# A change to a kernel

A Trainium2 kernel in Tile. Each change is traced through the code before it is run; then its result is given, and at the end why.

## The inputs

From the reference program:

~~~python
kernel_name = 'mk_macaron_d1_jaxref_r8_0ca6c4'
~~~

The reference program's inputs, by name, type and shape:

~~~text
L0_attn_x: float32 [8, 512, 128]
L0_attn_Wq: float32 [128, 128]
L0_attn_bq: float32 [128]
L0_attn_Wk: float32 [128, 128]
L0_attn_bk: float32 [128]
L0_attn_Wv: float32 [128, 128]
L0_attn_bv: float32 [128]
L0_attn_gamma: float32 [128]
L0_attn_beta: float32 [128]
L0_ffn_ln_gamma: float32 [128]
L0_ffn_ln_beta: float32 [128]
L0_ffn_router_w: float32 [8, 128]
L0_ffn_gate_up_w: float32 [8, 768, 128]
L0_ffn_down_w: float32 [8, 128, 384]
L0_ffn_shared_gate_up_w: float32 [256, 128]
L0_ffn_shared_down_w: float32 [128, 128]
~~~

## The kernel

This version passes the check below. Lines that stand in the diff are not repeated here, as marked.

~~~python
from contextlib import ExitStack
import concourse.bass as bass
import concourse.tile as tile
from concourse import mybir
from concourse.masks import make_identity
from concourse._compat import with_exitstack
F32 = mybir.dt.float32
F16 = mybir.dt.float16
U32 = mybir.dt.uint32
I32 = mybir.dt.int32
AF = mybir.ActivationFunctionType
ALU = mybir.AluOpType
AX = mybir.AxisListType
P = 128
H = 128
NB = 8
W = 4
NE = 8
NF = 3
FF = NF * P
EW = 3 * FF
TOPK = 32
EPS = 1e-5
NEG_SLOPE = 0.01
TINY = 2.0**-126
TAKEN = -3.0e38
NG = 2
GB = NB // NG
GW = GB * W
GT = GW * P
NT = 2 * GT // P + NE - 1
NTP = (NT + 3) // 4 * 4
# ... lines 33 to 39 stand in the diff
@with_exitstack
def kernel_body(
    ctx: ExitStack,
    tc: tile.TileContext,
    x: bass.AP,
    wqkvT: bass.AP,
    bqk: bass.AP,
    bv: bass.AP,
    attn_gamma: bass.AP,
    attn_beta: bass.AP,
    ffn_gb: bass.AP,
    router_wT: bass.AP,
    expert_w: bass.AP,
    sh_gate_upT: bass.AP,
    sh_downT: bass.AP,
    out: bass.AP,
):
    nc = tc.nc
    x_t = x.rearrange("b (w p) h -> b p w h", p=P)
    out_t = out.rearrange("b (w p) h -> b p w h", p=P)
    const = ctx.enter_context(tc.tile_pool(name="const", bufs=1))
    wts = ctx.enter_context(tc.tile_pool(name="wts", bufs=1))
    xpool = ctx.enter_context(tc.tile_pool(name="xpool", bufs=NB))
    grp = ctx.enter_context(tc.tile_pool(name="grp", bufs=2))
    one = ctx.enter_context(tc.tile_pool(name="one", bufs=1))
    front = ctx.enter_context(tc.tile_pool(name="front", bufs=GB))
    attn = ctx.enter_context(tc.tile_pool(name="attn", bufs=GB))
    work = ctx.enter_context(tc.tile_pool(name="work", bufs=2))
    small = ctx.enter_context(tc.tile_pool(name="small", bufs=2 * GB))
    hid = ctx.enter_context(tc.tile_pool(name="hid", bufs=3))
    gat = ctx.enter_context(tc.tile_pool(name="gat", bufs=4))
    ps_gu = ctx.enter_context(tc.tile_pool(name="ps_gu", bufs=3, space=bass.MemoryType.PSUM))
    ps_t = ctx.enter_context(tc.tile_pool(name="ps_t", bufs=1, space=bass.MemoryType.PSUM))
    ps_y = ctx.enter_context(tc.tile_pool(name="ps_y", bufs=1, space=bass.MemoryType.PSUM))
    ps_m = ctx.enter_context(tc.tile_pool(name="ps_m", bufs=3, space=bass.MemoryType.PSUM))
    dram = ctx.enter_context(tc.tile_pool(name="dram", bufs=1, space=bass.MemoryType.DRAM))
    xs = [xpool.tile([P, W, H], F32, tag="x", name=f"x_{b}") for b in range(NB)]
    for b in range(GB):
        nc.sync.dma_start(xs[b], x_t[b])
    gb = const.tile([P, 2], F32, tag="gb", name="gb")
    nc.sync.dma_start(gb, ffn_gb)
    rwT = const.tile([P, NE], F32, tag="rwT", name="rwT")
    nc.sync.dma_start(rwT, router_wT)
    gus = wts.tile([P, 2, P], F32, tag="gus", name="gu_sh")
# ... lines 84 to 89 stand in the diff
    bv_sb = const.tile([P, 1, H], F32, tag="bv", name="bv_sb")
# ... lines 91 to 98 stand in the diff
        nc.sync.dma_start(bqk_sb, bqk)
        nc.sync.dma_start(bv_sb[:, 0, :], bv.to_broadcast([P, H]))
        nc.sync.dma_start(ga_sb[:, 0, :], attn_gamma.to_broadcast([P, H]))
        nc.sync.dma_start(be_sb[:, 0, :], attn_beta.to_broadcast([P, H]))
    ident = const.tile([P, P], F32, tag="ident", name="ident")
    make_identity(nc, ident)
    mhalf = const.tile([P, GW], F32, tag="mhalf", name="mhalf")
    nc.gpsimd.memset(mhalf, -0.5)
    ones = const.tile([P, P], F32, tag="ones", name="ones")
    nc.gpsimd.memset(ones, 1.0)
    before = const.tile([P, P], F32, tag="before", name="before")
    nc.gpsimd.memset(before, 1.0)
    nc.gpsimd.affine_select(
        before, before, [[1, P]], ALU.is_gt, 0.0, base=0, channel_multiplier=-1
    )
    tri = const.tile([P, NE, NE], F32, tag="tri", name="tri")
    nc.gpsimd.memset(tri, 1.0)
    nc.gpsimd.affine_select(
        tri, tri, [[1, NE], [-1, NE]], ALU.is_ge, 0.0, base=0, channel_multiplier=0
    )
    zero = const.tile([1, H], F32, tag="zero", name="zero")
    nc.gpsimd.memset(zero, 0.0)
    def iota(name, shape, pattern, base=0, channel_multiplier=0, dtype=F32):
        t = const.tile(shape, dtype, tag=name, name=name)
        nc.gpsimd.iota(
            t, pattern, base=base, channel_multiplier=channel_multiplier,
            allow_small_or_imprecise_dtypes=True,
        )
        return t
    rev8 = iota("rev8", [P, 1, NE], [[0, 1], [-1, NE]], base=NE)
    lane = iota("lane", [P, 1, P], [[0, 1], [1, P]])
    tno = iota("tno", [P, 1, NTP], [[0, 1], [1, NTP]])
    fills = iota("fills", [P, 1, GW], [[0, 1], [P, GW]])
    toks = const.tile([P, 2, GW, 1], F16, tag="toks", name="toks")
    for k in range(2):
        sign = 1 - 2 * k
        nc.gpsimd.iota(
            toks[:, k], [[sign * P, GW], [0, 1]], base=sign, channel_multiplier=sign,
            allow_small_or_imprecise_dtypes=True,
        )
    spare = iota("spare", [P, NTP], [[P, NTP]], base=1 + 2 * GT, channel_multiplier=1)
    PAD = GW // 2
    csum = []
    for i in range(2):
        t = const.tile([P, PAD + GW, NE], F32, tag=f"cs{i}", name=f"csum_{i}")
        nc.gpsimd.memset(t[:, 0:PAD, :], 0.0)
        csum.append(t)
    def stats(src, name):
        st = small.tile([P, W, 6], F32, tag="st", name=f"st{name}")
        mv = small.tile([P, W, 2], F32, tag="mv", name=f"mv{name}")
        for w in range(W):
            nc.vector.bn_stats(st[:, w, :], src[:, w, :])
        for w in range(W):
            nc.vector.bn_aggr(mv[:, w, :], st[:, w, :])
        return mv
    def scales(mv, name, factor=1.0, eps=EPS):
        ve = small.tile([P, W], F32, tag="ve", name=f"ve{name}")
        nc.gpsimd.tensor_scalar(ve, mv[:, :, 1], factor, eps, ALU.mult, ALU.add)
        rstd = small.tile([P, W], F32, tag="rstd", name=f"rstd{name}")
        nc.gpsimd.tensor_tensor(rstd, ve, mhalf[:, 0:W], ALU.pow)
        return rstd
    def shifts(mv, rstd, name):
        nb = small.tile([P, W], F32, tag="nb", name=f"nb{name}")
        nc.vector.scalar_tensor_tensor(nb, mv[:, :, 0], -1.0, rstd, ALU.mult, ALU.mult)
        return nb
    def normalize(dst, src, mv, rstd):
        for w in range(W):
            nc.vector.tensor_scalar(
                dst[:, w, :], src[:, w, :], mv[:, w, 0:1], rstd[:, w : w + 1],
                ALU.subtract, ALU.mult,
            )
    def normalize_act(dst, src, rstd, nb):
        for w in range(W):
            nc.scalar.activation(
                dst[:, w, :], src[:, w, :], AF.Identity,
                bias=nb[:, w : w + 1], scale=rstd[:, w : w + 1],
            )
    def transposed(src, name, n=W):
        tp = ps_m.tile([P, W, P], F32, tag="m", name=name)
        for w in range(n):
            nc.tensor.transpose(tp[:, w, :], src[:, w, :], ident)
        return tp
    routed = {}
    class Routing:
        pass
    def begin(key, g):
        r = routed[key, g] = Routing()
        r.rows = dram.tile([1 + GT, H], F32, tag=f"n{key}{g}", name=f"rows_{key}_{g}")
        r.ys = dram.tile([1 + 2 * GT + NTP * P, H], F32, tag=f"y{key}{g}", name=f"ys_{key}_{g}")
# ... lines 188 to 194 stand in the diff
        nm = f"_{key}_{b}"
        mv = stats(xb, nm)
# ... lines 197 to 211 stand in the diff
        for w in range(W):
            nc.tensor.matmul(lg[:, w, 0:NE], nT[:, w, :], rwT, start=True, stop=True)
# ... lines 214 to 219 stand in the diff
        pg = ps_m.tile([P, W, P], F32, tag="m", name=f"pgs_{key}_{b}")
        nc.tensor.matmul(pg, gus[:, 0, :], nT, start=True, stop=True)
        yield 0.6
        s = work.tile([P, W, P], F32, tag="ss", name=f"ss_{key}_{b}")
        nc.scalar.activation(s, pg, AF.Silu)
        pu = ps_m.tile([P, W, P], F32, tag="m", name=f"pus_{key}_{b}")
        nc.tensor.matmul(pu, gus[:, 1, :], nT, start=True, stop=True)
        yield 0.6
        nc.vector.tensor_tensor(s, pu, s, ALU.mult)
        yield 0.7
        ysh = ps_m.tile([P, W, H], F32, tag="m", name=f"ysh_{key}_{b}")
        for w in range(W):
            nc.tensor.matmul(ysh[:, w, :], s[:, w, :], dns, start=True, stop=True)
        yield 0.6
        nc.vector.tensor_tensor(xb, ysh, xb, ALU.add)
        yield 0.7
    def route(key, g):
        r = routed[key, g]
        lgs = r.lgs
        full = [P, GW, NE]
        def big(tag):
            return one.tile(full, F32, tag=tag, name=f"{tag}_{key}_{g}")
        def col(tag):
            return one.tile([P, GW, 1], F32, tag=tag, name=f"{tag}_{key}_{g}")
        mx, sm, m0, m1, i0 = (col(t) for t in ("mx", "sm", "m0", "m1", "i0"))
        pr, eq, o0, o1 = (big(t) for t in ("pr", "eq", "o0", "o1"))
        nc.vector.tensor_reduce(mx[:, :, 0], lgs, AX.X, ALU.max)
        yield 0.32
        nc.vector.tensor_tensor(pr, lgs, mx.to_broadcast(full), ALU.subtract)
        yield 0.32
        nc.scalar.activation(pr, pr, AF.Exp)
        nc.vector.tensor_reduce(sm[:, :, 0], pr, AX.X, ALU.add)
        yield 0.32
        nc.vector.reciprocal(sm, sm)
        yield 0.32
        nc.vector.tensor_tensor(pr, pr, sm.to_broadcast(full), ALU.mult)
        yield 0.32
        nc.vector.scalar_tensor_tensor(pr, pr, TINY, pr, ALU.is_ge, ALU.mult)
        yield 0.32
        def first(o, m):
            nc.vector.tensor_reduce(m[:, :, 0], pr, AX.X, ALU.max)
            yield 0.32
            nc.vector.tensor_tensor(eq, pr, m.to_broadcast(full), ALU.is_equal)
            yield 0.32
            nc.vector.tensor_tensor(eq, eq, rev8.to_broadcast(full), ALU.mult)
            yield 0.32
            nc.vector.tensor_reduce(i0[:, :, 0], eq, AX.X, ALU.max)
            yield 0.32
            nc.vector.tensor_tensor(
                o, rev8.to_broadcast(full), i0.to_broadcast(full), ALU.is_equal
            )
            yield 0.32
        yield from first(o0, m0)
# ... lines 273 to 278 stand in the diff
        yield 0.32
        nc.vector.tensor_copy(a[:, PAD:, :], own)
        yield 0.32
        step = 1
        while step < GW:
            nc.vector.tensor_tensor(
                c[:, PAD:, :], a[:, PAD:, :], a[:, PAD - step : PAD + GW - step, :], ALU.add
            )
            yield 0.32
            a, c = c, a
            step *= 2
        yield 1.0
        rank = ps_m.tile([P, W, P], F32, tag="m", name=f"rank_{key}_{g}")
        rank = rank.rearrange("p a b -> p (a b)")[:, 0 : (GW + 1) * NE]
# ... lines 293 to 298 stand in the diff
        nc.vector.tensor_copy(cnt[:, :, 0], rank[:, GW, :])
        yield 0.2
        nc.vector.tensor_tensor(
            cmp, cnt.to_broadcast([P, NE, GW]), fills.to_broadcast([P, NE, GW]), ALU.is_gt
        )
        yield 0.32
        tiles = one.tile([P, 1, NE], F32, tag="tiles", name=f"tiles_{key}_{g}")
        nc.vector.tensor_reduce(tiles[:, 0, :], cmp, AX.X, ALU.add)
        yield 0.32
        upto = one.tile([P, NE, NE], F32, tag="upto", name=f"upto_{key}_{g}")
        nc.vector.tensor_tensor(upto, tri, tiles.to_broadcast([P, NE, NE]), ALU.mult)
        yield 0.32
        end = one.tile([P, 1, NE], F32, tag="end", name=f"end_{key}_{g}")
        nc.vector.tensor_reduce(end[:, 0, :], upto, AX.X, ALU.add)
        yield 0.32
        base = one.tile([P, 1, NE], F32, tag="base", name=f"base_{key}_{g}")
        nc.vector.tensor_tensor(base, end, tiles, ALU.subtract)
        yield 0.2
        nc.vector.tensor_scalar(base, base, float(P), None, ALU.mult)
        yield 0.2
        at = big("at")
        nc.vector.tensor_tensor(at, rank[:, 0:GW, :], base.to_broadcast(full), ALU.add)
        yield 0.2
        posf = one.tile([P, 2, GW], F32, tag="posf", name=f"posf_{key}_{g}")
        for k, o in ((0, o0), (1, o1)):
            nc.vector.tensor_tensor(eq, o, at, ALU.mult)
            yield 0.32
            nc.vector.tensor_reduce(posf[:, k, :], eq, AX.X, ALU.add)
            yield 0.32
        pos = one.tile([P, 2 * GW, 1], U32, tag="pos", name=f"pos_{key}_{g}")
        nc.vector.tensor_copy(pos[:, :, 0], posf.rearrange("p k w -> p (k w)"))
        yield 0.2
        lo = one.tile([P, 2 * GW, 1], U32, tag="lo", name=f"lo_{key}_{g}")
        nc.vector.tensor_scalar(lo, pos, P - 1, None, ALU.bitwise_and)
        yield 0.32
        hi = one.tile([P, 2 * GW, 1], U32, tag="hi", name=f"hi_{key}_{g}")
        nc.vector.tensor_scalar(hi, pos, 7, None, ALU.logical_shift_right)
        yield 0.32
        hot = one.tile([P, 2 * GW, NTP], F16, tag="hot", name=f"hot_{key}_{g}")
        nc.vector.tensor_tensor(
            hot, tno.to_broadcast([P, 2 * GW, NTP]), hi.to_broadcast([P, 2 * GW, NTP]),
            ALU.is_equal,
        )
        yield 1.5
        for k in range(2):
            h = hot[:, k * GW : (k + 1) * GW, :]
            nc.vector.tensor_tensor(h, h, toks[:, k].to_broadcast([P, GW, NTP]), ALU.mult)
            yield 0.8
        inv = ps_m.tile([P, W, P], F32, tag="m", name=f"inv_{key}_{g}")
        inv = inv.rearrange("p a b -> p (a b)")[:, 0:NTP]
        part, all_lanes = 8, []
        for q in range(0, 2 * GW, part):
            lanes = gat.tile([P, part, P], F16, tag="lanes", name=f"lanes_{key}_{g}_{q}")
            nc.vector.tensor_tensor(
                lanes, lane.to_broadcast([P, part, P]),
                lo[:, q : q + part, :].to_broadcast([P, part, P]), ALU.is_equal,
            )
            all_lanes.append(lanes)
            yield 1.2
        yield 1.0
        for q, lanes in zip(range(0, 2 * GW, part), all_lanes):
            for j in range(part):
                i = q + j
                nc.tensor.matmul(
                    inv, lanes[:, j, :], hot[:, i, :], start=(i == 0), stop=(i == 2 * GW - 1)
                )
        r.src = grp.tile([P, NTP], U32, tag="src", name=f"src_{key}_{g}")
        signed = one.tile([P, NTP], F32, tag="signed", name=f"signed_{key}_{g}")
        nc.vector.tensor_copy(signed, inv)
        yield 0.2
        nc.vector.scalar_tensor_tensor(r.src, signed, -1.0, signed, ALU.mult, ALU.max)
        yield 0.2
        whose = one.tile([P, NTP, NE], F32, tag="whose", name=f"whose_{key}_{g}")
        nc.vector.tensor_tensor(
            whose, end.to_broadcast([P, NTP, NE]),
            tno.rearrange("p o t -> p t o").to_broadcast([P, NTP, NE]), ALU.is_le,
        )
        yield 0.5
        ex = one.tile([P, NTP], F32, tag="ex", name=f"ex_{key}_{g}")
        nc.vector.tensor_reduce(ex, whose, AX.X, ALU.add)
        yield 0.5
        r.off = grp.tile([P, NTP], I32, tag="off", name=f"off_{key}_{g}")
        nc.vector.tensor_scalar(r.off, ex, float(NE - 1), float(EW), ALU.min, ALU.mult)
        yield 0.32
        second = one.tile([P, NTP], F32, tag="second", name=f"second_{key}_{g}")
        nc.vector.tensor_scalar(second, signed, 0.0, float(GT), ALU.is_lt, ALU.mult)
        yield 0.2
        r.dst = grp.tile([P, NTP], U32, tag="dst", name=f"dst_{key}_{g}")
        nc.vector.tensor_tensor(second, second, r.src, ALU.add)
        yield 0.2
        nobody = one.tile([P, NTP], F32, tag="nobody", name=f"nobody_{key}_{g}")
        nc.vector.scalar_tensor_tensor(nobody, signed, 0.0, spare, ALU.is_equal, ALU.mult)
# ... lines 391 to 415 stand in the diff
                self.got[c][:, j, :], None, self.r.rows,
# ... lines 417 to 438 stand in the diff
            pu = ps_gu.tile([P, FF], F32, tag="gu", name=f"pu_{self.nm}_{t}")
            nc.tensor.matmul(pu, xT, ew[:, bass.ds(o + FF, FF)], start=True, stop=True)
            s = hid.tile([P, NF, P], F32, tag="s", name=f"s_{self.nm}_{t}")
            nc.scalar.activation(s.rearrange("p f t -> p (f t)"), pg, AF.Silu)
            self.hs[t], self.ps[t] = s, pu
        def mult(self, t):
            sf = self.hs[t].rearrange("p f t -> p (f t)")
            nc.vector.tensor_tensor(sf, self.ps.pop(t), sf, ALU.mult)
        def flip(self, t):
            s = self.hs[t]
            tp = ps_t.tile([P, NF, P], F32, tag="t", name=f"hTp_{self.nm}_{t}")
            for f in range(NF):
                nc.tensor.transpose(tp[:, f, :], s[:, f, :], ident)
            hT = hid.tile([P, NF, P], F32, tag="hT", name=f"hT_{self.nm}_{t}")
            nc.scalar.copy(hT, tp)
# ... lines 454 to 460 stand in the diff
                nc.tensor.matmul(
# ... lines 462 to 487 stand in the diff
    def combine(key, b):
        g, i = divmod(b, GB)
        r = routed[key, g]
        xb = xs[b]
        yg = r.yg[b]
        for w in range(W):
            for k in range(2):
                q = i * W + w
                nc.vector.scalar_tensor_tensor(
                    xb[:, w, :], yg[:, k, w, :], r.gates[:, k, q : q + 1], xb[:, w, :],
                    ALU.mult, ALU.add,
                )
            if w % 2:
                yield 1.4
    def attention(b):
        xb = xs[b]
        h = attn.tile([P, W, H], F32, tag="h", name=f"ha_{b}")
        mv = stats(xb, f"_a_{b}")
        yield 1.3
        rstd = scales(mv, f"_a_{b}")
        yield 0.2
        normalize_act(h, xb, rstd, shifts(mv, rstd, f"_a_{b}"))
        nc.gpsimd.tensor_tensor(xb, xb, be_sb.to_broadcast([P, W, H]), ALU.add)
        yield 0.5
        tp = transposed(h, f"hTp_{b}")
        yield 0.3
        hT = attn.tile([P, W, P], F32, tag="a0", name=f"haT_{b}")
        nc.scalar.copy(hT, tp)
        yield 0.3
        qkT, pqk = [], []
        for i, s in enumerate("qk"):
            pq = ps_m.tile([P, W, P], F32, tag="m", name=f"p{s}_{b}")
            nc.tensor.matmul(pq, wqkv[:, i, :], hT, start=True, stop=True)
            yield 0.4
            t = attn.tile([P, W, P], F32, tag=f"a{i + 1}", name=f"{s}T_{b}")
            nc.scalar.activation(t, pq, AF.Identity, bias=bqk_sb[:, i : i + 1])
            qkT.append(t)
        pv = ps_m.tile([P, W, H], F32, tag="m", name=f"pv_{b}")
        for w in range(W):
            nc.tensor.matmul(pv[:, w, :], hT[:, w, :], wqkv[:, 2, :], start=True, stop=True)
# ... lines 528 to 537 stand in the diff
        tk = attn.tile([P, W, P], F32, tag="a0", name=f"tk_{b}")
        src = sc
        for r in range(TOPK // 8):
            m8 = small.tile([P, W, 8], F32, tag="am8", name=f"am8_{b}_{r}")
            for w in range(W):
                nc.vector.max(m8[:, w, :], src[:, w, :])
            if r == 0:
                nm = small.tile([P, W], F32, tag="nm", name=f"nm_{b}")
                nc.vector.tensor_scalar(nm, m8[:, :, 0], -1.0, None, ALU.mult)
            yield 0.9
            for w in range(W):
                nc.vector.match_replace(tk[:, w, :], m8[:, w, :], src[:, w, :], TAKEN)
            src = tk
            yield 1.1
            if r == 0:
                for w in range(W):
                    nc.scalar.activation(
                        sc[:, w, :], sc[:, w, :], AF.Exp, bias=nm[:, w : w + 1]
# ... lines 556 to 566 stand in the diff
        po = ps_m.tile([P, W, H], F32, tag="m", name=f"po_{b}")
        for w in range(W):
            nc.tensor.matmul(po[:, w, :], pT[:, w, :], v[:, w, :], start=True, stop=True)
        yield 0.4
        o = attn.tile([P, W, H], F32, tag="a2", name=f"o_{b}")
        for w in range(W):
            nc.scalar.activation(o[:, w, :], po[:, w, :], AF.Copy, scale=rs[:, w, :])
        yield 0.4
        nc.vector.scalar_tensor_tensor(o, o, NEG_SLOPE, o, ALU.mult, ALU.max)
        yield 0.7
        nc.gpsimd.tensor_tensor(o, o, h, ALU.add)
        yield 0.3
        mv = stats(o, f"_o_{b}")
        yield 1.3
        rstd = scales(mv, f"_o_{b}")
        yield 0.2
        normalize_act(o, o, rstd, shifts(mv, rstd, f"_o_{b}"))
        yield 0.4
        nc.gpsimd.tensor_tensor(o, o, ga_sb.to_broadcast([P, W, H]), ALU.mult)
        yield 0.3
        nc.vector.tensor_tensor(xb, xb, o, ALU.add)
        yield 0.7
    def chain(*gens):
        for g in gens:
            yield from g
    def together(gens, lag=0, least=0.0):
        live, n = dict(enumerate(gens)), 0
        while live:
            spent = 0.0
            for i in list(live):
                if n >= i * lag:
                    try:
                        cost = next(live[i])
                    except StopIteration:
                        del live[i]
                        continue
                    spent += cost
                    yield cost
            n += 1
            if live and spent < least:
                yield least - spent
    class Beside:
        def __init__(self):
            self.gens, self.credit = [], 0.0
        def add(self, gen):
            self.gens.append(gen)
        def step(self):
            while self.gens:
                try:
                    return next(self.gens[0])
                except StopIteration:
                    self.gens.pop(0)
            return None
        def spend(self, us):
            self.credit += us
            while self.credit > 0:
                cost = self.step()
                if cost is None:
                    self.credit = 0.0
                    return
                self.credit -= cost
        def drain(self, until=lambda: False):
            while not until() and self.step() is not None:
                pass
            self.credit = 0.0
    def blocks(g):
        return range(g * GB, (g + 1) * GB)
    beside = Beside()
    def attend(g):
# ... lines 636 to 642 stand in the diff
        yield from route(1, g)
# ... lines 644 to 746 stand in the diff
    from concourse.bass_utils import run_bass_kernel_spmd
    a = {k: np.asarray(v) for k, v in inputs.items()}
    down = a["L0_ffn_down_w"].transpose(0, 2, 1).reshape(NE, NF, P, H).transpose(0, 2, 1, 3)
    arrays = {
        "x": a["L0_attn_x"],
        "wqkvT": np.stack([a["L0_attn_Wq"].T, a["L0_attn_Wk"].T, a["L0_attn_Wv"].T]),
        "bqk": np.stack([a["L0_attn_bq"], a["L0_attn_bk"]], axis=1),
        "bv": a["L0_attn_bv"][None],
        "attn_gamma": a["L0_attn_gamma"][None],
        "attn_beta": a["L0_attn_beta"][None],
        "ffn_gb": np.stack([a["L0_ffn_ln_gamma"], a["L0_ffn_ln_beta"]], axis=1),
        "router_wT": a["L0_ffn_router_w"].T,
        "expert_w": np.concatenate(
            [a["L0_ffn_gate_up_w"].transpose(0, 2, 1), down.reshape(NE, P, NF * H)], axis=2
        ),
        "sh_gate_upT": a["L0_ffn_shared_gate_up_w"].T,
        "sh_downT": a["L0_ffn_shared_down_w"].T,
    }
    arrays = {f"in_{k}": np.ascontiguousarray(v) for k, v in arrays.items()}
    nc = bacc.Bacc("TRN2", target_bir_lowering=False, num_devices=1)
    args = [
        nc.dram_tensor(k, v.shape, mybir.dt.from_np(v.dtype), kind="ExternalInput").ap()
        for k, v in arrays.items()
    ]
    out = nc.dram_tensor("out_x", a["L0_attn_x"].shape, F32, kind="ExternalOutput").ap()
    with tile.TileContext(nc) as tc:
        kernel_body(tc, *args, out)
    r = run_bass_kernel_spmd(nc, [arrays], core_ids=[0])
    return r.results[0]["out_x"]
~~~

## The check

Each version is built for the chip and then run in the instruction-level simulator with its race detector on. The run must end, and the outputs must be finite and agree with the reference within bounds. A version can fail by a data race, a semaphore race, a deadlock, NaN or inf, wrong values, a read of memory that it has not written, or a refusal by the build. The simulator fills memory that was never written with NaN and refuses most reads of bytes that still belong to an earlier tile. Tile gives a tile its slot at its first write; tiles of one tag take their slots in the order in which the code first writes them, while other ready work may be reordered; a deadlock over slots is found when the kernel is built.

## Change 1, to the kernel above

~~~diff
--- before.py
+++ after.py
@@ -33,7 +33,8 @@
 CH = 4
 LAG = 4
 LEAST = 1.5
-HEAD = 0.3
+HEAD = 1.5
+LANDING = 12.0
 AHEAD = 12
 LAST = 5
 BUDGET = (2.5, 4.2, 4.2, 2.5)
@@ -84,6 +85,8 @@
     nc.sync.dma_start(gus, sh_gate_upT.rearrange("h (c f) -> h c f", f=P))
     dns = wts.tile([P, H], F32, tag="dns", name="dn_sh")
     nc.sync.dma_start(dns, sh_downT)
+    for b in range(GB, NB):
+        nc.sync.dma_start(xs[b], x_t[b])
     ew = wts.tile([P, NE * EW], F32, tag="ew", name="ew")
     wqkv = const.tile([P, 3, H], F32, tag="wqkv", name="wqkv")
     bqk_sb = const.tile([P, 2], F32, tag="bqk", name="bqk_sb")
@@ -91,8 +94,6 @@
     ga_sb = const.tile([P, 1, H], F32, tag="ga", name="ga_sb")
     be_sb = const.tile([P, 1, H], F32, tag="be", name="be_sb")
     def load_rest():
-        for b in range(GB, NB):
-            nc.sync.dma_start(xs[b], x_t[b])
         for e in range(NE):
             nc.sync.dma_start(ew[:, e * EW : (e + 1) * EW], expert_w[e])
         nc.sync.dma_start(wqkv, wqkvT.rearrange("t h o -> h t o"))
@@ -188,7 +189,7 @@
         nc.sync.dma_start(r.rows[0:1, :], zero)
         r.lgs = grp.tile([P, GW, NE], F32, tag="lgs", name=f"lgs_{key}_{g}")
         r.nT, r.yg = {}, {}
-    def norm(key, b):
+    def norm(key, b, on_act=True):
         g, i = divmod(b, GB)
         r = routed[key, g]
         xb = xs[b]
@@ -197,15 +198,17 @@
         yield 1.3
         rstd = scales(mv, nm, 1.0 + EPS, EPS * EPS)
         yield 0.2
-        nb = shifts(mv, rstd, nm)
         n = front.tile([P, W, H], F32, tag="n1", name=f"n1_{key}_{b}")
-        normalize_act(n, xb, rstd, nb)
+        if on_act:
+            normalize_act(n, xb, rstd, shifts(mv, rstd, nm))
+        else:
+            normalize(n, xb, mv, rstd)
         rows_t = r.rows[1 : 1 + GT, :].rearrange("(b w p) h -> b p w h", p=P, w=W)
         nc.sync.dma_start(rows_t[i], n)
-        yield 1.0
+        yield 1.6
         tp = transposed(n, f"nTp_{key}_{b}")
         yield 0.2
-        nT = r.nT[b] = front.tile([P, W, P], F32, tag="nT", name=f"nT_{key}_{b}")
+        nT = r.nT[b] = front.tile([P, W, P], F32, tag="nT", bufs=2 * GB, name=f"nT_{key}_{b}")
         nc.scalar.activation(nT, tp, AF.Identity, bias=gb[:, 1:2], scale=gb[:, 0:1])
         yield 0.2
         lg = ps_m.tile([P, W, P], F32, tag="m", name=f"lg_{key}_{b}")
@@ -214,6 +217,30 @@
         yield 0.4
         nc.vector.tensor_copy(r.lgs[:, i * W : (i + 1) * W, :], lg[:, :, 0:NE])
         yield 0.3
+    def shared_early(key, b):
+        g = b // GB
+        xb, nT = xs[b], routed[key, g].nT[b]
+        pg = ps_m.tile([P, W, P], F32, tag="m", name=f"pgs_{key}_{b}")
+        nc.tensor.matmul(pg, gus[:, 0, :], nT, start=True, stop=True)
+        yield 0.6
+        s = work.tile([P, W, P], F32, tag="ss", name=f"ss_{key}_{b}")
+        nc.scalar.activation(s, pg, AF.Silu)
+        pu = ps_m.tile([P, W, P], F32, tag="m", name=f"pus_{key}_{b}")
+        nc.tensor.matmul(pu, gus[:, 1, :], nT, start=True, stop=True)
+        yield 0.6
+        u = work.tile([P, W, P], F32, tag="us", name=f"us_{key}_{b}")
+        nc.scalar.copy(u, pu)
+        yield 0.6
+        nc.gpsimd.tensor_tensor(s, u, s, ALU.mult)
+        yield 0.6
+        ysh = ps_m.tile([P, W, H], F32, tag="m", name=f"ysh_{key}_{b}")
+        for w in range(W):
+            nc.tensor.matmul(ysh[:, w, :], s[:, w, :], dns, start=True, stop=True)
+        yield 0.6
+        nc.scalar.copy(u, ysh)
+        yield 0.6
+        nc.gpsimd.tensor_tensor(xb, u, xb, ALU.add)
+        yield 0.6
     def shared(key, b):
         g = b // GB
         xb, nT = xs[b], routed[key, g].nT[b]
@@ -273,6 +300,10 @@
         nc.vector.scalar_tensor_tensor(pr, o0, -4.0, pr, ALU.mult, ALU.add)
         yield 0.32
         yield from first(o1, m1)
+        th = col("th")
+        r.gates = grp.tile([P, 2, GW], F32, tag="gates", name=f"gates_{key}_{g}")
+        nc.vector.tensor_tensor(th, m0, m1, ALU.subtract)
+        yield 0.2
         a, c = csum
         own = big("own")
         nc.vector.tensor_tensor(own, o0, o1, ALU.add)
@@ -293,6 +324,7 @@
         rank = rank.rearrange("p (w e) -> p w e", e=NE)
         nc.tensor.matmul(rank, ones, a[:, PAD - 1 :, :], start=True, stop=False)
         nc.tensor.matmul(rank[:, 0:GW, :], before, own, start=False, stop=True)
+        nc.scalar.activation(th, th, AF.Tanh, scale=0.5)
         yield 1.5
         cmp = one.tile([P, NE, GW], F32, tag="cmp", name=f"cmp_{key}_{g}")
         cnt = one.tile([P, NE, 1], F32, tag="cnt", name=f"cnt_{key}_{g}")
@@ -391,25 +423,26 @@
         yield 0.2
         nc.vector.tensor_tensor(r.dst, second, nobody, ALU.add)
         yield 0.2
-        th = col("th")
-        nc.vector.tensor_tensor(th, m0, m1, ALU.subtract)
-        yield 0.32
-        nc.scalar.activation(th, th, AF.Tanh, scale=0.5)
-        r.gates = grp.tile([P, 2, GW], F32, tag="gates", name=f"gates_{key}_{g}")
         nc.vector.tensor_scalar(r.gates[:, 0, :], th[:, :, 0], 0.25, 0.25, ALU.mult, ALU.add)
-        yield 0.32
+        yield 0.2
         nc.vector.tensor_scalar(r.gates[:, 1, :], th[:, :, 0], -0.25, 0.25, ALU.mult, ALU.add)
-        yield 0.32
+        yield 0.2
     last_put = []
     apart = const.tile([1, 1], F32, tag="apart", name="apart")
     class Experts:
         def __init__(self, key, g):
             self.r, self.nm = routed[key, g], f"{key}_{g}"
-            self.got, self.offs, self.hs, self.ps, self.ys = {}, {}, {}, {}, {}
+            self.got, self.offs, self.hs, self.ps = {}, {}, {}, {}
+            self.ys, self.yb = {}, {}
             self.group = f"ys_{key}_{g}"
+            sizes = [1, 1, 2] if (key, g) == (0, 0) else [CH]
+            while sum(sizes) < NT:
+                sizes.append(min(CH, NT - sum(sizes)))
+            self.chunks = [(sum(sizes[:c]), n) for c, n in enumerate(sizes)]
+            self.where = [(c, j) for c, n in enumerate(sizes) for j in range(n)]
         def fetch(self, t):
             last_put.clear()
-            c, j = divmod(t, CH)
+            c, j = self.where[t]
             if j == 0:
                 self.got[c] = gat.tile([P, CH, H], F32, tag="xg", name=f"xg_{self.nm}_{c}")
             nc.gpsimd.indirect_dma_start(
@@ -417,22 +450,23 @@
                 bass.IndirectOffsetOnAxis(ap=self.r.src[:, t : t + 1], axis=0),
             )
         def turn(self, c):
-            n = min(CH, NT - c * CH)
+            t0, n = self.chunks[c]
             tp = transposed(self.got[c], f"xTp_{self.nm}_{c}", n)
-            xT = gat.tile([P, CH, P], F32, tag="xT", name=f"xT_{self.nm}_{c}")
+            xT = gat.tile([P, CH, P], F32, tag="xT", bufs=3, name=f"xT_{self.nm}_{c}")
             nc.scalar.activation(
                 xT[:, 0:n, :], tp[:, 0:n, :], AF.Identity, bias=gb[:, 1:2], scale=gb[:, 0:1]
             )
             _, vals = nc.values_load_multi_w_load_instructions(
-                self.r.off[0:1, c * CH : c * CH + CH], engines=[mybir.EngineType.PE],
+                self.r.off[0:1, t0 : t0 + n], engines=[mybir.EngineType.PE],
                 min_val=0, max_val=(NE - 1) * EW,
                 skip_runtime_bounds_check_because="clamped to the last expert's offset",
             )
             for j in range(n):
-                self.offs[c * CH + j] = vals[j]
+                self.offs[t0 + j] = vals[j]
             self.got[c] = xT
         def up(self, t):
-            xT = self.got[t // CH][:, t % CH, :]
+            c, j = self.where[t]
+            xT = self.got[c][:, j, :]
             o = self.offs[t]
             pg = ps_gu.tile([P, FF], F32, tag="gu", name=f"pg_{self.nm}_{t}")
             nc.tensor.matmul(pg, xT, ew[:, bass.ds(o, FF)], start=True, stop=True)
@@ -454,7 +488,7 @@
             self.hs[t] = hT
         def down(self, t):
             hT, o = self.hs.pop(t), self.offs[t]
-            c, j = divmod(t, CH)
+            c, j = self.where[t]
             if j == 0:
                 self.ys[c] = ps_y.tile([P, CH, H], F32, tag="y", name=f"y_{self.nm}_{c}")
             for f in range(NF):
@@ -462,26 +496,36 @@
                     self.ys[c][:, j, :], hT[:, f, :], ew[:, bass.ds(o + 2 * FF + f * H, H)],
                     start=(f == 0), stop=(f == NF - 1),
                 )
-        def bring(self, c):
-            n = min(CH, NT - c * CH)
-            yb = gat.tile([P, CH, H], F32, tag="yb", name=f"yb_{self.nm}_{c}")
-            nc.scalar.copy(yb[:, 0:n, :], self.ys[c][:, 0:n, :])
-            self.ys[c] = yb
+        def bring(self, t):
+            c, j = self.where[t]
+            n = self.chunks[c][1]
+            if c == len(self.chunks) - 1:
+                a, b = j, j + 1
+            elif j == n - 1:
+                a, b = 0, n
+            else:
+                return []
+            if a == 0:
+                self.yb[c] = gat.tile(
+                    [P, CH, H], F32, tag="yb", bufs=3, name=f"yb_{self.nm}_{c}"
+                )
+            nc.scalar.copy(self.yb[c][:, a:b, :], self.ys[c][:, a:b, :])
+            return range(t - (b - a) + 1, t + 1)
         def put(self, t):
-            c, j = divmod(t, CH)
+            c, j = self.where[t]
             if last_put:
                 nc.gpsimd.memset(apart, 0.0)
             last_put.append(t)
             put = nc.gpsimd.indirect_dma_start(
                 self.r.ys, bass.IndirectOffsetOnAxis(ap=self.r.dst[:, t : t + 1], axis=0),
-                self.ys[c][:, j, :], None,
+                self.yb[c][:, j, :], None,
             ).ins
             tc.declare_no_dep(put, group=self.group, reason="rows of other tokens")
             tc.add_to_no_dep_group(self.group, put)
     def load(key, b):
         g, i = divmod(b, GB)
         r = routed[key, g]
-        yg = r.yg[b] = gat.tile([P, 2, W, H], F32, tag="yg", name=f"yg_{key}_{b}")
+        yg = r.yg[b] = gat.tile([P, 2, W, H], F32, tag="yg", bufs=3, name=f"yg_{key}_{b}")
         ys_t = r.ys[1 : 1 + 2 * GT, :].rearrange("(k b w p) h -> b k p w h", k=2, p=P, w=W)
         for k in range(2):
             nc.sync.dma_start(yg[:, k], ys_t[i, k])
@@ -528,10 +572,11 @@
         yield 0.4
         v = attn.tile([P, W, H], F32, tag="v", name=f"v_{b}")
         nc.vector.tensor_tensor(v, pv, bv_sb.to_broadcast([P, W, H]), ALU.add)
+        yield 0.7
         psc = ps_m.tile([P, W, P], F32, tag="m", name=f"psc_{b}")
         for w in range(W):
             nc.tensor.matmul(psc[:, w, :], qkT[0][:, w, :], qkT[1][:, w, :], start=True, stop=True)
-        yield 0.7
+        yield 0.4
         sc = attn.tile([P, W, P], F32, tag="sc", name=f"sc_{b}")
         nc.scalar.activation(sc, psc, AF.Copy, scale=float(H) ** -0.5)
         yield 0.3
@@ -556,11 +601,12 @@
                     )
         nc.vector.scalar_tensor_tensor(sc, tk, TAKEN, sc, ALU.is_equal, ALU.mult)
         yield 0.7
-        tp = transposed(sc, f"pTp_{b}")
         rs = small.tile([P, W, 1], F32, tag="rs", name=f"rs_{b}")
         nc.vector.tensor_reduce(rs[:, :, 0], sc, AX.X, ALU.add)
         nc.vector.reciprocal(rs, rs)
         yield 0.9
+        tp = transposed(sc, f"pTp_{b}")
+        yield 0.3
         pT = attn.tile([P, W, P], F32, tag="a1", name=f"pT_{b}")
         nc.scalar.copy(pT, tp)
         yield 0.3
@@ -636,7 +682,7 @@
         for b in blocks(g):
             load(0, b)
         begin(1, g)
-        yield 9.0
+        yield LANDING
         yield from together(
             (chain(combine(0, b), attention(b), norm(1, b)) for b in blocks(g)), LAG, LEAST
         )
@@ -644,103 +690,117 @@
     def finish(g):
         for b in blocks(g):
             load(1, b)
-        yield 6.0
+        yield LANDING
         for b in blocks(g):
             yield from combine(1, b)
             nc.sync.dma_start(out_t[b], xs[b])
+    def finish_last(g):
+        for b in blocks(g):
+            load(1, b)
+        r = routed[1, g]
+        for b in blocks(g):
+            xb, yg = xs[b], r.yg[b]
+            for w in range(W):
+                q = b % GB * W + w
+                nc.scalar.activation(
+                    yg[:, 1, w, :], yg[:, 1, w, :], AF.Copy, scale=r.gates[:, 1, q : q + 1]
+                )
+                nc.vector.scalar_tensor_tensor(
+                    xb[:, w, :], yg[:, 0, w, :], r.gates[:, 0, q : q + 1], xb[:, w, :],
+                    ALU.mult, ALU.add,
+                )
+            nc.gpsimd.tensor_tensor(xb, xb, yg[:, 1], ALU.add)
+            nc.sync.dma_start(out_t[b], xb)
+    fetchable = set()
     def ready(gen, stage):
         yield from gen
         fetchable.add(stage)
-    tc_guard = tc.manual_schedule()
-    with tc_guard:
-        for g in range(NG):
-            begin(0, g)
-        first = Beside()
-        first.add(together(norm(0, b) for b in blocks(0)))
-        first.drain()
-        load_rest()
-        fetchable = set()
-        nc.gpsimd.tensor_scalar(dns, dns, 0.5, None, ALU.mult)
-        other = Beside()
-        other.add(together((chain(shared(0, b), norm(0, b + GB)) for b in blocks(0)), 1))
-        other.add(together((shared(0, b) for b in blocks(1)), 1))
-        for cost in ready(route(0, 0), 0):
-            other.spend(cost * HEAD)
+    def rounds(gens, n):
+        for _ in range(n):
+            for g in gens:
+                next(g, None)
+    def stream():
         stages = [(0, 0), (0, 1), (1, 0), (1, 1)]
-        ex = []
         tiles = [(s, t) for s in range(len(stages)) for t in range(NT)]
-        asked = 0
-        def ask(n, upto):
-            nonlocal asked
-            while n and asked < min(upto, len(tiles)) and tiles[asked][0] in fetchable:
-                s, t = tiles[asked]
-                if s == len(ex):
-                    ex.append(Experts(*stages[s]))
-                ex[s].fetch(t)
-                asked += 1
-                n -= 1
-        def chunk_of(i):
-            s, t = tiles[i]
-            return s, t // CH
-        turned = set()
-        def turn(i):
-            if i < len(tiles) and chunk_of(i) not in turned:
-                s, c = chunk_of(i)
-                last = s * NT + min(NT, (c + 1) * CH)
-                if last <= asked:
-                    turned.add((s, c))
-                    ex[s].turn(c)
-        puts, brings = [], []
-        def put(n):
-            while n and puts:
-                s, t = puts.pop(0)
-                ex[s].put(t)
-                n -= 1
-        ask(AHEAD, AHEAD)
-        beside.gens = other.gens
-        beside.add(ready(route(0, 1), 1))
+        ex, turned, puts, asked = [], set(), [], 0
         for i in range(len(tiles) + 2):
             s, t = tiles[min(i, len(tiles) - 1)]
+            closing = t >= NT - 6
             if i < len(tiles):
                 if t == NT - LAST and s + 1 < len(stages):
                     beside.drain(lambda: s + 1 in fetchable)
-                ask(2, i + AHEAD)
+                n = AHEAD if i == 0 else 2
+                upto = i + (5 if closing else AHEAD)
+                while n and asked < min(upto, len(tiles)) and tiles[asked][0] in fetchable:
+                    u, v = tiles[asked]
+                    if u == len(ex):
+                        ex.append(Experts(*stages[u]))
+                    ex[u].fetch(v)
+                    asked += 1
+                    n -= 1
+            def turn(i):
+                if i < asked:
+                    u, v = tiles[i]
+                    c = ex[u].where[v][0]
+                    if (u, c) not in turned and u * NT + sum(ex[u].chunks[c]) <= asked:
+                        turned.add((u, c))
+                        ex[u].turn(c)
+            def put(n):
+                while n and puts:
+                    u, v = puts.pop(0)
+                    ex[u].put(v)
+                    n -= 1
+            if i < len(tiles):
                 turn(i)
                 ex[s].up(t)
-            budget = BUDGET[s]
-            for j in brings:
-                ex[j[0]].bring(j[1])
-            brings = []
-            beside.spend(budget / 2)
+            if 3 <= i:
+                u, v = tiles[i - 3]
+                puts += [(u, k) for k in ex[u].bring(v)]
+            beside.spend(BUDGET[s] / 2)
             if i < len(tiles):
                 ex[s].mult(t)
                 turn(i + 2)
             if 1 <= i <= len(tiles):
                 u, v = tiles[i - 1]
                 ex[u].flip(v)
-            put(1 if len(puts) <= CH else 2)
-            beside.spend(budget / 2)
+            put(2 if closing or len(puts) > CH else 1)
+            beside.spend(BUDGET[s] / 2)
             if 2 <= i:
                 u, v = tiles[i - 2]
                 ex[u].down(v)
-                if v % CH == CH - 1 or v == NT - 1:
-                    c = v // CH
-                    if v == NT - 1:
-                        put(-1)
-                        ex[u].bring(c)
-                        for k in range(c * CH, NT):
-                            ex[u].put(k)
-                        if u == 0 or u == 1:
-                            beside.add(ready(attend(u), u + 2))
-                            beside.add(together((shared(1, b) for b in blocks(u)), 1))
-                        if u == 2:
-                            beside.add(finish(0))
-                    else:
-                        brings.append((u, c))
-                        puts += [(u, k) for k in range(c * CH, (c + 1) * CH)]
+            if 3 <= i and tiles[i - 3][1] == NT - 1:
+                u = tiles[i - 3][0]
+                put(-1)
+                if u < 2:
+                    beside.add(ready(attend(u), u + 2))
+                    beside.add(together((shared(1, b) for b in blocks(u)), 1))
+                if u == 2:
+                    beside.add(finish(0))
+        u, v = tiles[-1]
+        puts += [(u, k) for k in ex[u].bring(v)]
+        put(-1)
+    with tc.manual_schedule():
+        for g in range(NG):
+            begin(0, g)
+        now = [norm(0, b, b % 2 == 1) for b in blocks(0)]
+        soon = [norm(0, b) for b in blocks(1)]
+        rounds(now, 3)
+        rounds(soon, 1)
+        nc.gpsimd.tensor_scalar(dns, dns, 0.5, None, ALU.mult)
+        rounds(now, 1)
+        rounds(now, 1)
+        rounds(soon, 1)
+        load_rest()
+        rounds(now, 3)
+        beside.add(together(soon))
+        beside.add(together((shared_early(0, b) for b in blocks(0)), 1))
+        for cost in ready(route(0, 0), 0):
+            beside.spend(cost * HEAD)
+        beside.add(together((shared(0, b) for b in blocks(1)), 1))
+        beside.add(ready(route(0, 1), 1))
+        stream()
         beside.drain()
-        for _ in finish(1):
-            pass
+        finish_last(1)
 def kernel(**inputs):
     import numpy as np
     import concourse.bacc as bacc
~~~

### Trace

1. Hunks in order.
- HEAD, LANDING: pacing constants.
- Loads of `xs[4..7]` move out of `load_rest`, ahead of it.
- `norm`: optional `normalize` on VectorE; tag `nT` gets 8 slots.
- `shared_early`: new; tag `us` in `work`, PSUM tag `m`, GpSimd multiply and add.
- `route`: `th`, the `gates` tile and the Tanh move earlier.
- `Experts`: chunk sizes 1, 1, 2, 4… for stage (0,0); register loads of n values; `xT`, `yb` get 3 slots; `bring` works per tile.
- `load`: `yg` gets 3 slots.
- `attention`: yields added; the transpose follows the reduce.
- `finish_last`: new; scales `yg[:, 1]` in place.
- `stream` and the prologue: new issue order under `tc.manual_schedule()`.

2. Constants. GB=4, GW=16, GT=2048, NT=32+7=39, NTP=40. Stage (0,0): 4+8·4=36, then 3; chunk starts 0, 1, 2, 4, …, 36. Other stages: nine of 4, then 3 at 36. `r.off[0:1, 36:39]` lies inside 40 columns.

3. SBUF, per partition. Added: `nT` 4×2 KiB = 8 KiB, `us` 2×2 KiB = 4 KiB. Removed: `xT` 2, `yb` 2, `yg` 4 KiB. Net growth is 4 KiB. Visible total: `ew` 8·1152·4 = 36 KiB, `xs` 16, `front` 8+16, `attn` tags h, a0, a1, a2, v, sc 48, `work` 8, `hid` 9, `gat` lanes 8, xg 8, xT 6, yb 6, yg 12: 181 KiB. Pool `one` adds about 8 KiB (hot 2.5, whose 1.25, five 512 B tiles, small ones), `const` about 7, `gus`/`dns` 1.5, `grp` 2.5, `small` up to 3. That is near 203 KiB against about 208 usable; the declaration of `wqkv` and padding are counted only roughly, so the margin is thin but positive.

4. Prologue, tag `m` (3 banks). Segments of `norm`: 1 stats, 2 scales, 3 normalize and DMA, 4 transposes into `tp`, 5 `nT` activation, 6 `lg` matmuls, 7 copy to `lgs`. `rounds(now, 3)` runs segments 1 to 3. The first `rounds(now, 1)` runs segment 4 for blocks 0 to 3: tp0, tp1, tp2 take the three slots and tp3 needs tp0 released. Does that close a cycle? tp0's reader is `nc.scalar.activation(nT, tp, ...)`, written later but on ScalarE. Ahead of it on ScalarE stand only `normalize_act` for blocks 1 and 3, which need no PSUM. So nT0 runs, tp0 frees, tp3 proceeds. The old code ran `together(norm(0, b) ...)` with lag 0, the same four-wide order. Segment 6: lg0 follows tp3 on TensorE and takes tp1's slot; lg2 takes tp3's after nT3; lg3 needs lg0, freed by the VectorE copy, which has only stats of `soon` and the `now` work ahead. No cycle forms.

5. Round count. `now` receives 3+1+1+3 = 8 calls: seven yields and the stop, so `lgs` for group 0 is fully written before `route(0, 0)` reads it. `soon` receives 2, then continues in `beside`.

6. Tag `n1` (4 slots). Group 1's `n` waits for group 0's, whose readers (row DMA, transposes) are all written earlier. Tag `nT`: group 1's four tiles are now written before `shared_early` has read group 0's, so eight are live; `bufs=2 * GB` supplies exactly eight. Key 1's tiles follow `shared_early(0, b)` of group 0 and `shared(0, b)` of group 1 in `beside` order.

7. `soon` interleaved with `route(0, 0)`. Route yields 0.32, giving credit 0.48 each. `soon` costs 4×(1.6+0.2+0.2+0.4+0.3) = 10.8. Route reaches `rank` after about 7.7 of cost, credit 11.5, so `soon` is finished and `shared_early` has begun. While `soon` ran, VectorE's route instructions waited only on ScalarE's Exp, issued at route's third segment; ScalarE ahead of it held only `normalize_act` and the `nT` activations of group 0, which ask for no PSUM slot. lg3 of `soon` waits on a VectorE copy behind route instructions that need nothing from TensorE.

8. `shared_early` against `rank`. `rank` holds one `m` slot from its matmuls to `nc.vector.tensor_tensor(at, rank[:, 0:GW, :], ...)`. Can VectorE be blocked between? Those instructions read only `rank` and SBUF tiles, and `shared_early` puts nothing on VectorE, so once written `rank` always drains. Its own slot wait depends on pg, pu, ysh being read by ScalarE. pg and pu are read in the following segment; with lag 1 a round writes ysh0, then pu2 and pg3: readers Silu(pg3) and copy(pu2) come next round.

9. Tags `ss`, `us` (2 slots), lag 1. Segments: A pg; B s, pu; C u; D multiply; E ysh matmuls; F copy; G add. Block b runs segment k in round b+k. ScalarE order: round 1 s0; round 2 u0, s1; round 3 u1, s2. s2 needs s0's slot, freed by E0 in round 4 on TensorE. TensorE order: round 0 pg0; 1 pu0, pg1; 2 pu1, pg2; 3 pu2, pg3; 4 ysh0. Slots, with `rank` left aside: pg0, pu0, pg1 fill; pu1 takes pg0's, pg2 takes pu0's (after u0), pu2 takes pg1's (after s1), pg3 takes pu1's (after u1, ahead of s2). Then pg2, pu2, pg3 hold all three banks. ysh0 needs a bank: pg2 frees by `nc.scalar.activation(s, pg, AF.Silu)` for s2, which needs s0's slot, which frees only after the ysh0 matmuls read s0. pu2 and pg3 are read on ScalarE behind s2. That is a cycle.

10. A second cycle, on ScalarE alone with GpSimd. Round 4: E0, D1, then C2 `nc.scalar.copy(u, pu)` writes u2 while u0 and u1 are live. u0 frees after G0, `nc.gpsimd.tensor_tensor(xb, u, xb, ALU.add)`, which needs F0 `nc.scalar.copy(u, ysh)` from round 5. Under the manual order F0 stands behind C2 on ScalarE; the Trainium skill, "PSUM — Partial Sum Buffer", states that this queue is strict FIFO. Should ready work be reordered so that F0 passes C2, step 9 still has to be checked.

11. Check of step 9 against the passing `shared`, also lag 1 with `ss` at 2 slots. Segments: A pg; B s, pu; C multiply on VectorE; D ysh; E add. Round 3: ysh0 comes before pu2 and pg3. Holders then are pu1 (freed by C1 in round 3 on VectorE, needing only s1), pg2 and pg1's freed slot, so ysh0 gets a bank. The extra segment in `shared_early` pushes ysh0 behind pu2 and pg3 in tag `m` first-write order, which reordering does not alter. In round 4, s3 also needs s1's slot. In the written order step 9's cycle therefore holds; `rank` only removes another bank.

12. Remaining places. `bring(i-3)` precedes `down(i-2)`, so the single `y` bank is read before the next chunk writes it. The loop ends at i=157, bringing tile 154; the tail brings 155. `finish_last` loads four `yg` into three slots; yg0's readers are on compute engines, and its store follows load 3 on the same queue without blocking it. `dns` is halved before its first use. GpSimd operands `u`, `s`, `xb` are all SBUF. `th` is written before the Tanh.

13. Weighing. The space margin is only a possible fault. The slot cycle in `shared_early` among tags `m` and `ss`, with `us` adding a second, follows from the first-write order and should be found at build. The forecast is a deadlock.

Verdict before the run: it deadlocks (chance of passing: 6 in 100).

### Result

The version deadlocked.

~~~text
DeadlockException: Deadlock detected!
Tile ss_0_2_531 (needed by I-532, InstActivation from kernel.py::227) is waiting for a slot of tag 'ss' of pool 'work' (bufs=2); all of that tag's slots are held by ss_0_0_506, ss_0_1_518.
Tile ysh_0_0_541 (needed by I-542, InstMatmult from kernel.py::238) is waiting for a slot of tag 'm' of pool 'ps_m' (bufs=3); all of that tag's slots are held by pgs_0_2_522, pgs_0_3_537, pus_0_2_533.
If the tiles on a line above must be live at the same time, raise bufs= for their tag or give some of them another tag.
  line 832, in kernel: with tile.TileContext(nc) as tc:
~~~

## Trying a fix

Step 9's cycle: `ss_0_2` waits behind `ss_0_0` and `ss_0_1`, while `ysh_0_0` waits behind `pgs_0_2`, `pus_0_2`, `pgs_0_3`. The repair can write E0 and G0 before B2 and C2 need their slots; lag 2 does that without adding SBUF tiles.

~~~diff
--- before.py
+++ after.py
@@ -794,5 +794,5 @@
         rounds(now, 3)
         beside.add(together(soon))
-        beside.add(together((shared_early(0, b) for b in blocks(0)), 1))
+        beside.add(together((shared_early(0, b) for b in blocks(0)), 2))
         for cost in ready(route(0, 0), 0):
             beside.spend(cost * HEAD)
~~~

With lag 2, E0 falls in round 4 and the write of s2 in round 5; G0 precedes C2 in round 6. At most two `m` tiles of `shared_early` are live, so `rank` makes three. Tags `ss` and `us` never exceed two, and space is unchanged. Later stages of `stream`, hidden until now, remain the risk, with the thin SBUF margin; a pass is likely. Chance of passing: 82 in 100.

The patched version passed the check.

The run confirms that staggering by two gives a legal order for `shared_early` and that no fault hid behind it in the simulator; the patched version was not run on a chip. The patch cures the fault and gives up part of the overlap between neighbouring blocks. The slot counts are another place: by step 9 `ss` would have to grow, and by step 10 `us` too if ScalarE keeps the written order. That is untested. Pacing and chunk sizes were not tested alone.

## Why change 1 failed

The rule comes from the check's description: a tile takes its slot at its first write, and tiles of one tag are first written in code order. In the written order, a slot request is safe when the last reader of the tile it displaces is already written and the requests of that reader, and of what it waits for or stands behind, are safe. It can also be safe with a reader written later, if neither that reader nor anything it waits for stands behind the request: in step 4 `tp3` asks before `tp0`'s reader is written, and ScalarE can still run that reader.

The passing kernel's `shared` kept to this at the same lag of 1, because its shorter chain wrote the `ysh` matmuls a round earlier. The added `nc.scalar.copy(u, pu)` segment took that protection away.

On a chip. The build stops while the instructions are being ordered, so no program exists and nothing reaches a chip.

The trace in hindsight. Step 9 decided it, and step 11 explained why `shared` escaped.

Step 8 is false where it says a round writes ysh0, then pu2 and pg3: pu2 and pg3 are written in round 3 and ysh0 in round 4, as step 9 has it.

Step 10's second cycle on `us` is not in the message, and no run tested it alone. The patched version lacks it, since C2 follows G0 in round 6.

Step 3's space doubt is settled, since the patched version allocates the same tiles. The same pass clears the outcomes of steps 4 to 7 and 12 in the simulator.

Step 7's "about 7.7" is a miscount: the printed yields before `rank` sum to 23×0.32+0.2+1.0 = 8.56, credit 12.84, which leaves its conclusion standing. Step 3 counts five 512 B tiles in pool `one`; there are seven (`pr`, `eq`, `o0`, `o1`, `own`, `at`, `cmp`).

To carry over. When a staggered generator gains a segment between a tile's first write and its last read, list each tag's first writes round by round at the given lag. When all slots of a tag are held, check whether the last reader of one of the tiles that hold them is written before the next tile asks for a slot, and that this reader can get its own output slot. Where the reader is written later, there is a deadlock only if the reader, or something it waits for, waits in turn on that request; follow its queue and its slots to see.
